# A change to a kernel

A Trainium2 kernel in raw Bass. Each change is traced through the code before it is run; then its result is given, and at the end why.

## The inputs

From the reference program:

~~~python
kernel_name = 'mk_decoder_postln_d1_seqx_r4_97d4a1'
~~~

The reference program's inputs, by name, type and shape:

~~~text
x: float32 [32, 128, 1024]
ctx_4096: float32 [32, 128, 1024]
L0_attn_wq: float32 [1024, 1024]
L0_attn_wk: float32 [256, 1024]
L0_attn_wv: float32 [256, 1024]
L0_attn_wo: float32 [1024, 1024]
L0_xattn_weight: float32 [128, 128, 3]
L0_ffn_A: float32 [8, 16, 1024]
L0_ffn_B: float32 [8, 1024, 16]
L0_ffn_Wr: float32 [8, 1024]
L0_ffn_br: float32 [8]
~~~

## The kernel

This version passes the check below. Parts that the changes do not touch are left out, as marked.

~~~python
from contextlib import ExitStack
import numpy as np
import concourse.bass as bass
from concourse import mybir
F32 = mybir.dt.float32
F32R = mybir.dt.float32r
ALU = mybir.AluOpType
ACT = mybir.ActivationFunctionType
AX = mybir.AxisListType
B, S, D = 32, 128, 1024
P = 128
KT = D // P
HEADS, KVH, DH = 32, 8, 32
NU = 2
NI = KVH // NU
NJ = HEADS // KVH
NC = NU * NJ
HALF = DH // 2
BANK = 512
KV = KVH * DH
NG = 3
SLOTS = NG * KT
R, H = 16, 8
HR = H * R
LOWW = HR + H
FFN_SCALE = float(H) * 2.0
LN_EPS = 1e-5
COS_EPS = 1e-8
MASKED = 1e30
TAPS = 3
CB = D // P
SIM_PAD = 16
SIM_TABLE = (0, 0, 1, 2, 2)
SB = 32
QB = S // SB
RUNS = [(-(-S * m // TAPS), S * (m + 1) // TAPS) for m in range(TAPS)]
EDGES = [RUNS[m][1] for m in range(TAPS - 1)]
TB = (3, 2, 1, 0)
assert [SIM_TABLE[2 * e + k] for e in range(2) for k in range(TAPS)] == \
    [(TAPS * c + k) // S for c in EDGES for k in range(TAPS)]
def after(t, per, k):
    return t * per + k
def arrivals(t, par):
    return (t - par) * (16 // 2) + 16
def wait(eng, sem, count):
    if isinstance(count, int) and count <= 0:
        return
    eng.wait_ge(sem, count)
def valid(t):
    return not isinstance(t, int) or 0 <= t < B
def at_step(t, n):
    return isinstance(t, int) and t == n
def steps(eng, step, first, last, lead, tail):
    lo, hi = first + lead, last - tail + 1
    assert lo % 2 == 0 and hi % 2 == 0
    for t in range(first, lo):
        step(t, t % 2)
    with eng.Fori(lo // 2, hi // 2) as i:
        step(i * 2, 0)
        step(i * 2 + 1, 1)
    for t in range(hi, last + 1):
        step(t, t % 2)
def later_weights(weights):
    lo = weights[:, NG * KT * BANK:2 * NG * KT * BANK]
    both = weights[:].rearrange("p (l m) -> p l m", l=2)
    rest = KT * D + D
    return (both[:, :, 0:KT * D].rearrange("p l (t n) -> p l t n", t=KT),
            both[:, :, KT * D:rest],
            lo[:, rest:rest + 2 * TAPS * P].rearrange("p (l n) -> p l n", l=2))
def build(nc, xT, x, ctx_in, wqkv, wo, wx, wa, wb, br, rope, mask, ident, out):
    ot_dram = nc.dram_tensor("ot_scratch", [B, P, D], F32, kind="Internal").ap()
    cs_dram = nc.dram_tensor("cs_scratch", [B, 2, D], F32, kind="Internal").ap()
    p_dram = nc.dram_tensor("p_scratch", [2, NU, P, QB, QB, NI, SB], F32, kind="Internal").ap()
    q_dram = nc.dram_tensor("q_scratch", [2, NU, P, NI, NJ, SB], F32, kind="Internal").ap()
    sim_dram = nc.dram_tensor("sim_scratch", [B, len(SIM_TABLE), D + SIM_PAD], F32, kind="Internal").ap()
    with ExitStack() as both:
        weights = both.enter_context(nc.sbuf_tensor("weights", [P, 2 * NG * KT * BANK], F32R))
        raw = both.enter_context(nc.sbuf_tensor("raw", [P, 2, D], F32))
        halves = both.enter_context(nc.sbuf_tensor("halves", [P, 2, 2, KT, S], F32R))
        wo_ps = [both.enter_context(nc.psum_tensor(f"wo_ps{n}", [P, BANK], F32)) for n in range(2)]
        xn0 = both.enter_context(nc.sbuf_tensor("xn0", [P, D], F32))
        handoff = (
            xn0, [both.enter_context(nc.semaphore(f"xn_in{n}")) for n in range(2)],
            [both.enter_context(nc.semaphore(f"o_in{n}")) for n in range(2)],
            both.enter_context(nc.semaphore("o_hi")),
            both.enter_context(nc.semaphore("o_lo")),
            both.enter_context(nc.semaphore("wo_done")),
            [both.enter_context(nc.semaphore(f"ot_out{n}")) for n in range(NU)],
            both.enter_context(nc.semaphore("ot_read")),
            both.enter_context(nc.semaphore("sim_made")),
            both.enter_context(nc.semaphore("sim_out")),
# ... lines 92 to 97 left out
def part1(nc, ctx, weights, raw, halves, wo_ps, handoff, xT, ctx_in, wqkv, wo, wx, wb,
          rope, mask, ident, x, ot_dram, cs_dram, sim_dram, p_dram, q_dram):
    def sb(name, shape, dt=F32):
        return ctx.enter_context(nc.sbuf_tensor(name, shape, dt))
    def ps(name):
        return ctx.enter_context(nc.psum_tensor(name, [P, BANK], F32))
    def sem(name):
        return ctx.enter_context(nc.semaphore(name))
# ... lines 106 to 123 left out
    pexp = sb("pexp", [P, 2, BANK])
    psum_row = sb("psum_row", [P, 2, NI])
    prec = sb("prec", [P, 2, NI])
    pn = sb("pn", [P, 2, BANK])
    blocks = sb("blocks", [P, NU, QB, QB, NI, SB])
    pt = sb("pt", [P, NU, NJ, QB, NI, SB])
    ot = sb("ot", [P, NU, BANK])
    ctx_t = sb("ctx_t", [P, (CB + 1) * S])
    sq = sb("sq", [P, D])
    nb = sb("nb", [P, D])
    csum = sb("csum", [P, 2, CB])
    qkv_ps = wo_ps
    s_ps = [ps(f"s_ps{i}") for i in range(NI)]
    turn_ps = ps("turn_ps")
    pv_ps = ps("pv_ps")
    consts_in = sem("consts_in")
    w_in = [sem(f"w_in{n}") for n in range(4)]
    w_hi = sem("w_hi")
    w_lo = sem("w_lo")
    set_up = sem("set_up")
    x_in = [sem("x_in0"), sem("x_in1")]
    c_in = sem("c_in")
    x_hi = sem("x_hi")
    x_lo = sem("x_lo")
    qkv_done = sem("qkv_done")
    rope_read = sem("rope_read")
    roped = sem("roped")
    k_turned = sem("k_turned")
    kt_in = sem("kt_in")
    q_turned = sem("q_turned")
    q_out = [sem(f"q_out{u}") for u in range(NU)]
    qt_in = [sem(f"qt_in{u}") for u in range(NU)]
    scored = sem("scored")
    masked = sem("masked")
    expd = sem("expd")
    inverted = sem("inverted")
    scaled = sem("scaled")
    v_in = sem("v_in")
    turned = sem("turned")
    p_out = [sem(f"p_out{u}") for u in range(NU)]
    p_in = [sem(f"p_in{u}") for u in range(NU)]
    pv_done = sem("pv_done")
    sq_done = sem("sq_done")
    nb_done = sem("nb_done")
    summed = sem("summed")
    cs_out = sem("cs_out")
    held = sem("held")
    later_in = [sem(f"later_in{n}") for n in range(3)]
    later_hi = sem("later_hi")
    later_lo = [sem("later_lo_dve"), sem("later_lo_pool")]
    cs_in = sem("cs_in")
    cs_edge = sem("cs_edge")
    root = sem("root")
    cos_step = sem("cos_step")
    LAST = B + 1
    LEAD, TAIL = 4, 4
    PERIOD = SLOTS // NC
    AHEAD = 4
    BEHIND = 2
    SCORE_AT, LAST_SCORE_AT = 8, 5
    MOVES = 16 * QB
    SENT = 16 * 2
    STAGES = 4
    WK = 2
    GP = KT // WK
    PIECES = NG * GP
    HD = D // 2
    block = ctx.enter_context(nc.Block())
    def chunk(c):
        u, j = divmod(c, NC // NU)
        return u, TB[j], (TB[j] + 1) * SB
    def stage(n):
        u, i = divmod(n % STAGES, NI // WK)
        return blocks[:, u, i * 2:(i + 1) * 2].rearrange("p k j i q -> p k (j i q)")
    def w_piece(n, part):
        return w_sb[:, part, n // GP, (n % GP) * WK:(n % GP + 1) * WK, :]
    wo_sb, wb_sb, wx_sb = later_weights(weights)
    LATER = KT + 2
    BY_POOL = (1, 4, 8, 9)
    landing = [raw[:, 1], ctx_t[:, 0:D], sq[:]]
    def lands(n):
        return n % 3 if n < KT + 1 else 1
    def later_parts(n):
        src = landing[lands(n)]
        if n < KT:
            return [(src, wo_sb[:, 0, n], wo_sb[:, 1, n])]
        if n == KT + 1:
            return [(src, wb_sb[:, 0], wb_sb[:, 1])]
        return [(src[:, 0:TAPS * P], wx_sb[:, 0], wx_sb[:, 1])]
    def later_done(eng, n):
        by = n in BY_POOL
        wait(eng, later_lo[by], sum((m in BY_POOL) == by for m in range(n + 1)))
    QD = D // 4
    sqs, nbs, norm = nb[:, 0:QD + 1], nb[:, QD + 1:2 * QD + 1], nb[:, 2 * QD + 1:3 * QD + 2]
    own, right, ot_last = kept
    @block.sync
    def _(sp):
        def load_x(t, par):
            wait(sp, x_lo, after(t - 2, 2, 2))
            sp.dma_start(xraw[:, par], xT[t]).then_inc(x_in[par], 16)
        def load_ctx(t):
            wait(sp, sq_done, after(t - 1, 1, 1))
            wait(sp, nb_done, after(t - 1, 2, 2))
            first = ctx_in[t, 0, 0:1]
            sp.dma_start(ctx_t[:], bass.AP(tensor=first.tensor, offset=first.offset,
                                           ap=[[CB * S, P], [1, (CB + 1) * S]])).then_inc(c_in, 16)
        def move_v(t, par):
            wait(sp, pv_done, after(t - 2, NU, NU))
            wait(sp, rope_read, after(t, NG, 1))
            sp.dma_start(v_t[:, par], v_new[:]).then_inc(v_in, 16)
        def send_q(t, par, u):
            wait(sp, q_turned, after(t, NU, u + 1))
            sp.dma_start(q_dram[par, u], qb[u].rearrange("p (i j q) -> p i j q", i=NI, j=NJ)).then_inc(q_out[u], 16)
        def fetch_q(t, par, u):
            wait(sp, scored, after(t - 1, NU, u + 1))
            wait(sp, q_out[u], after(t, 16, 16))
            for i in range(NI):
                dst = qt[i * DH:(i + 1) * DH, u].rearrange("p (b n) -> p b n", b=QB)
                src = q_dram[par, u, :, i].rearrange("(b d) j q -> d b (j q)", b=QB)
                sp.dma_start(dst, src).then_inc(qt_in[u], 16)
        def send_p(a, par, u, part):
            keys, rows = ((slice(0, QB), slice(2, QB)), (slice(0, 2), slice(0, 2)))[part]
            wait(sp, turned, after(a, NC, NJ * u + 2 * part + 2))
            sp.dma_start(p_dram[par, u, :, keys, rows], blocks[:, u, keys, rows]).then_inc(p_out[u], 16)
        def fetch_p(a, par, u):
            if at_step(a, 0):
                sp.wait_ge(set_up, 2)
            wait(sp, pv_done, after(a - 1, NU, u + 1))
            wait(sp, p_out[u], after(a, SENT, SENT))
            for kb in range(QB):
                src = p_dram[par, u, :, kb, kb:].rearrange("(j k) b i q -> k j b i q", j=NJ)
                sp.dma_start(pt[kb * SB:(kb + 1) * SB, u, :, kb:], src).then_inc(p_in[u], 16)
        def load_later(n):
            if n == 0:
                wait(sp, x_lo, 2 * B)
            elif n == 1:
                wait(sp, sq_done, B)
                wait(sp, nb_done, 2 * B)
            elif n == 2:
                wait(sp, sq_done, B)
            else:
                later_done(sp, max(m for m in range(n) if lands(m) == lands(n)))
            dst, arrived = landing[lands(n)], later_in[lands(n)]
            if n < KT:
                sp.dma_start(dst, wo[:, n, :]).then_inc(arrived, 16)
            elif n == KT + 1:
                sp.dma_start(dst, wb).then_inc(arrived, 16)
            else:
                sp.dma_start(dst[:, 0:TAPS * P], wx).then_inc(arrived, 16)
        def load_o(t):
            wait(sp, x_lo, 2 * (B - 1 + t))
            if t == 1:
                later_done(sp, KT - 2)
            for u in range(NU):
                wait(sp, ot_out[u], after(t, 16, 16))
            sp.dma_start(raw[:, t], ot_dram[t]).then_inc(o_in[t], 16)
        def load_sums():
            sums = cs_dram[0, 0, 0:1]
            sp.wait_ge(cs_out, 16 * B)
            sp.wait_ge(summed, B)
            for dst, at, width in ((sqs, 0, QD + 1), (nbs, D, QD)):
                sp.dma_start(dst, bass.AP(tensor=sums.tensor, offset=sums.offset + at,
                                          ap=[[2 * D, B], [QD, 4], [1, width]])).then_inc(cs_in, 16)
        def store_zeros():
            sp.wait_ge(set_up, 1)
            for row in range(2):
                sp.dma_start(sim_dram[:, row, 0:1], zero[0:B, :],
                             allow_slow_non_contiguous=True).then_inc(sim_out, 16)
        def store_own():
            sp.wait_ge(sim_made, 1)
            sp.dma_start(sim_row(sim_dram, 2, 0), own).then_inc(sim_out, 16)
        sp.dma_start(xraw[:, 0], xT[0]).then_inc(x_in[0], 16)
        for n in range(PIECES):
            wait(sp, w_lo, n - STAGES + 1)
            sp.dma_start(stage(n), wqkv[n // GP, :, (n % GP) * WK:(n % GP + 1) * WK, :]).then_inc(w_in[n % STAGES], 16)
            if n == GP + 1:
                sp.dma_start(rope_t[:], rope).then_inc(consts_in, 16)
                sp.dma_start(mask_t[:], mask).then_inc(consts_in, 16)
                sp.dma_start(id_t[:], ident).then_inc(consts_in, 16)
        load_x(1, 1)
        load_ctx(0)
        store_zeros()
        def step(t, par):
            a, b = t - 1, t - 2
            if at_step(t, 0):
                load_x(2, 0)
                send_q(0, 0, 0)
                fetch_q(0, 0, 0)
            if valid(b):
                send_p(b, par, 1, 1)
            if valid(a):
                send_q(a, 1 - par, 1)
            if valid(t + 1):
                load_ctx(t + 1)
            if at_step(t, B - 1):
                load_later(0)
                load_later(1)
                load_o(0)
            if at_step(t, B):
                load_sums()
                load_later(5)
                load_later(6)
            if valid(b):
                fetch_p(b, par, 1)
            if valid(a):
                fetch_q(a, 1 - par, 1)
            if valid(b):
                wait(sp, ot_read, after(b, NU, 1))
                sp.dma_start(ot_dram[b, :, 0:BANK], ot[:, 0]).then_inc(ot_out[0], 16)
            if at_step(t, LAST):
                store_own()
            if at_step(t, B):
                load_later(7)
                load_later(8)
                load_o(1)
                wait(sp, q_out[1], 16 * B)
                sp.dma_start(xn0[:], x[0]).then_inc(xn_in[0], 16)
            if at_step(t, B - 1):
                load_later(2)
            if valid(t + 2) and not at_step(t, 0):
                load_x(t + 2, par)
            if valid(a):
                send_p(a, 1 - par, 0, 0)
            if valid(t):
                wait(sp, sq_done, after(t, 1, 1))
                wait(sp, summed, after(t, 1, 1))
                sums = cs_dram[t, 0, 0:1]
                sp.dma_start(bass.AP(tensor=sums.tensor, offset=sums.offset, ap=[[CB, P], [D, 2], [1, CB]]),
                             csum[:]).then_inc(cs_out, 16)
            if valid(a):
                send_p(a, 1 - par, 0, 1)
            if at_step(t, B - 1):
                load_later(3)
            if at_step(t, B):
                load_later(9)
            if at_step(t, B - 1):
                load_later(4)
            if valid(t) and not at_step(t, 0):
                send_q(t, par, 0)
            if valid(a):
                fetch_p(a, 1 - par, 0)
            if valid(t) and not at_step(t, 0):
                fetch_q(t, par, 0)
            if valid(b) and not at_step(b, B - 1):
                wait(sp, ot_read, after(b, NU, 2))
                sp.dma_start(ot_dram[b, :, BANK:D], ot[:, 1]).then_inc(ot_out[1], 16)
            if valid(t):
                move_v(t, par)
            if valid(a):
                send_p(a, 1 - par, 1, 0)
        steps(sp, step, 0, LAST, LEAD, TAIL)
        sp.wait_ge(ot_out[0], 16 * B)
        sp.wait_ge(ot_out[1], 16 * (B - 1))
    @block.tensor
    def _(pe):
        def project(t, par, g, k):
            if g == 0 and k == 0:
                wait(pe, x_lo, after(t, 2, 2))
            if k == 0:
                wait(pe, rope_read, after(t, NG, g - 1))
            if isinstance(t, int) and t == 0 and k % WK == 0:
                pe.wait_ge(w_lo, g * GP + k // WK + 1)
            for n, (xl, wl) in enumerate(((0, 0), (0, 1), (1, 0))):
                mm = pe.matmul(qkv_ps[(par + g) % 2][:], xs[:, par, xl, k], w_sb[:, wl, g, k],
                               start=(k == 0 and n == 0), stop=(k == KT - 1 and n == 2))
            if k == KT - 1:
                mm.then_inc(qkv_done, 1)
        def turn_k(t, par):
            wait(pe, roped, after(t, NG, 1))
            wait(pe, kt_in, after(t - 1, 1, 1))
            for u in range(NU):
                mm = pe.transpose(turn_ps[:, u * P:(u + 1) * P], rot1[:, par, KV + u * P:KV + (u + 1) * P], id_t[:])
            mm.then_inc(k_turned, 1)
        def score(a, par, u):
            wait(pe, qt_in[u], after(a, 16 * NI, 16 * NI))
            wait(pe, kt_in, after(a, 1, 1))
            wait(pe, masked, after(a, NC, NJ * u))
            for c in range(u * NJ, (u + 1) * NJ):
                _, tb, w = chunk(c)
                for i in range(NI):
                    rows = slice(i * DH, (i + 1) * DH)
                    mm = pe.matmul(s_ps[i][:, tb * P:tb * P + w], qt[rows, u, tb * P:(tb + 1) * P],
                                   kt[rows, par, u * P:u * P + w], start=True, stop=True,
                                   tile_position=(i * DH, 0))
            mm.then_inc(scored, 1)
        def weigh(a, par, u):
            wait(pe, p_in[u], after(a, MOVES, MOVES))
            if u == 0:
                wait(pe, v_in, after(a, 16, 16))
            wait(pe, ot_read, after(a, NU, u))
            for i in range(NI):
                g = NI * u + i
                mm = pe.matmul(pv_ps[32 * i:32 * i + 32, :].rearrange("d (j b q) -> d j b q", j=NJ, b=QB),
                               v_t[:, par, g * DH:(g + 1) * DH],
                               pt[:, u, :, :, i], start=True, stop=True,
                               tile_position=(0, 32 * i))
            mm.then_inc(pv_done, 1)
        def project_out(n, k):
            if n == 0 and k == 0:
                wait(pe, o_lo, 2)
            if n == 0:
                later_done(pe, k)
            if k == 0:
                wait(pe, rope_read, after(B - 1, NG, n + 2))
            for m, (ol, wl) in enumerate(((0, 0), (0, 1), (1, 0))):
                mm = pe.matmul(wo_ps[n][:], halves[:, 0, ol, k], wo_sb[:, wl, k, n * BANK:(n + 1) * BANK],
                               start=(k == 0 and m == 0), stop=(k == KT - 1 and m == 2))
            if k == KT - 1:
                mm.then_inc(wo_done, 1)
        def step(t, par):
            a, b = t - 1, t - 2
            if at_step(t, 0):
                for s in range(SLOTS):
                    if s == 2 * KT:
                        pe.wait_ge(consts_in, 48)
                        turn_k(0, 0)
                    project(0, 0, s // KT, s % KT)
                for k in range(AHEAD):
                    project(1, 1, 0, k)
                return
            burst = LAST_SCORE_AT if at_step(t, B) else SCORE_AT
            for s in range(SLOTS):
                if valid(b):
                    if s % (NJ * PERIOD) == burst:
                        weigh(b, par, s // (NJ * PERIOD))
                if valid(a):
                    if s % (NJ * PERIOD) == burst:
                        score(a, 1 - par, s // (NJ * PERIOD))
                if valid(t):
                    if s == 20:
                        turn_k(t, par)
                    if not (at_step(t, 1) and s < AHEAD):
                        project(t, par, s // KT, s % KT)
                if at_step(t, B) and s % PERIOD > 0:
                    project_out(s % PERIOD - 1, s // PERIOD)
        steps(pe, step, 0, LAST, LEAD, TAIL)
    @block.vector
    def _(dve):
        def rotate(t, par, g):
            r = (par + g) % 2
            src, width = qkv_ps[r], KV if g == 0 else BANK
            tab = rope_t[:, 1 if g == 0 else 0]
            heads = width // DH
            wait(dve, qkv_done, after(t, NG, g + 1))
            wait(dve, roped, after(t, NG, g - 1))
            if g == 2:
                wait(dve, k_turned, after(t, 1, 1))
            q3 = src[:, 0:width].rearrange("p (h d) -> p h d", d=DH)
            o1 = rot1[:, r, 0:width].rearrange("p (h d) -> p h d", d=DH)
            o2 = rot2[:, r, 0:width].rearrange("p (h d) -> p h d", d=DH)
            cos = tab[:, 0, 0].unsqueeze(1).broadcast_to([P, heads, DH])
            dve.tensor_tensor(o1, q3, cos, ALU.mult)
            sin = tab[:, 1, 0].rearrange("p (z d) -> p z d", z=2).unsqueeze(1).broadcast_to([P, heads, 2, HALF])
            first = src[:, HALF:HALF + 1]
            swapped = bass.AP(tensor=first.tensor, offset=first.offset,
                              ap=[list(first.ap[0]), [DH, heads], [-HALF, 2], [1, HALF]])
            ins = dve.tensor_tensor(o2.rearrange("p h (z d) -> p h z d", z=2), swapped, sin, ALU.mult)
            if g == 0:
                wait(dve, v_in, after(t, 16, 0))
                ins = dve.tensor_copy(v_new[:], src[:, KV:2 * KV])
            ins.then_inc(rope_read, 1)
        def mask_min(a, c):
            u, tb, w = chunk(c)
            wait(dve, scored, after(a, NU, u + 1))
            wait(dve, expd, after(a, NC, c - 1))
            dve.sem_inc(held)
            for i in range(NI):
                ins = dve.tensor_tensor_reduce(sm[:, c % 2, i * P:i * P + w], s_ps[i][:, tb * P:tb * P + w],
                                               mask_t[:, P - w:P], 1.0, 3e38, ALU.add, ALU.min, smin[:, c % 2, i:i + 1])
            ins.then_inc(masked, 1)
        def invert(a, c):
            wait(dve, expd, after(a, NC, c + 1))
            wait(dve, scaled, after(a, NC, c - 1))
            dve.reciprocal(prec[:, c % 2], psum_row[:, c % 2]).then_inc(inverted, 1)
        def turn_q(t, u):
            wait(dve, roped, after(t, NG, 2 + u))
            wait(dve, q_out[u], after(t, 16, 0))
            dve.transpose(qb[u].rearrange("p (i j q) -> p i j q", i=NI, j=NJ), qn[u].rearrange("p (j i d) -> p i j d", j=NJ, i=NI)).then_inc(q_turned, 1)
        def turn_p(a, c):
            u, tb, w = chunk(c)
            wait(dve, scaled, after(a, NC, c + 1))
            if c % NJ == 0:
                wait(dve, p_out[u], after(a, SENT, 0))
            probs = pn[:, c % 2].rearrange("p (i b k) -> p b i k", i=NI, b=QB)
            dve.transpose(blocks[:, u, 0:tb + 1, tb], probs[:, 0:tb + 1]).then_inc(turned, 1)
        def low_later(n):
            dve.wait_ge(later_hi, n + 1)
            for src, hi, lo in later_parts(n):
                ins = dve.tensor_tensor(lo, src, hi.bitcast(F32), ALU.subtract)
            ins.then_inc(later_lo[0], 1)
        def sum_neighbours(t):
            wait(dve, nb_done, after(t, 2, 2))
            wait(dve, cs_out, after(t, 16, 0))
            dve.tensor_reduce(csum[:, 1], nb[:].rearrange("p (j s) -> p j s", s=S), AX.X, ALU.add).then_inc(summed, 1)
        def invert_norms():
            dve.wait_ge(root, 1)
            dve.tensor_scalar(norm, norm, COS_EPS, None, ALU.max).then_inc(cos_step, 1)
            dve.wait_ge(cos_step, 1)
            dve.reciprocal(norm, norm).then_inc(cos_step, 1)
        def cosine(m):
            value, total = ((own, sqs[:, 0:QD]), (right, nbs))[m]
            if m == 0:
                dve.wait_ge(o_lo, 2)
            dve.wait_ge(cos_step, 2 + m)
            dve.tensor_tensor(value, norm[:, 0:QD], norm[:, m:QD + m], ALU.mult).then_inc(cos_step, 1)
            dve.wait_ge(cos_step, 3 + m)
            dve.tensor_tensor(value, value, total, ALU.mult).then_inc(sim_made, 1)
        for n in range(PIECES):
            dve.wait_ge(w_hi, n + 1)
            dve.tensor_tensor(w_piece(n, 1), stage(n), w_piece(n, 0).bitcast(F32), ALU.subtract).then_inc(w_lo, 1)
            if n == 2 * GP - 1:
                dve.wait_ge(consts_in, 48)
                rotate(0, 0, 0)
            if n == PIECES - 2:
                rotate(0, 0, 1)
        def step(t, par):
            a, b = t - 1, t - 2
            if at_step(t, 0):
                dve.wait_ge(x_hi, 2)
                dve.tensor_tensor(xs[:, 1, 1], xraw[:, 1], xs[:, 1, 0].bitcast(F32), ALU.subtract).then_inc(x_lo, 2)
                turn_q(0, 0)
                return
            for p in range(NC):
                if p == 0 and valid(a):
                    rotate(a, 1 - par, 2)
                if p == 0 and valid(b):
                    invert(b, NC - 1)
                    turn_p(b, NC - 2)
                    turn_p(b, NC - 1)
                if p == 0 and valid(a):
                    turn_q(a, 1)
                if p == NJ and valid(a):
                    invert(a, NJ - 1)
                if p == NJ and valid(t):
                    rotate(t, par, 1)
                if p == NJ and valid(a):
                    turn_p(a, NJ - 2)
                    turn_p(a, NJ - 1)
                if p == NJ and valid(t):
                    turn_q(t, 0)
                if valid(a):
                    mask_min(a, p)
                if p == 1 and valid(t):
                    rotate(t, par, 0)
                if p % NJ > 0 and valid(a):
                    invert(a, p - 1)
                if at_step(t, 1) and p == 0:
                    sum_neighbours(0)
                if p == 3 and valid(t):
                    sum_neighbours(t)
                if p % NJ >= BEHIND and valid(a):
                    turn_p(a, p - BEHIND)
                if at_step(t, B - 1) and p in (4, 7):
                    low_later((p - 4) // 3 * 2)
                if at_step(t, B) and p == 0:
                    low_later(3)
                if at_step(t, B) and p == 3:
                    dve.wait_ge(cs_in, 32)
                    edge = sqs[:, QD:QD + 1]
                    dve.tensor_scalar(edge, edge, 0.0, None, ALU.max).then_inc(cs_edge, 1)
                if at_step(t, B) and p in (3, 4, 5):
                    low_later(p + 2)
            if at_step(t, LAST):
                invert_norms()
                cosine(0)
                cosine(1)
        steps(dve, step, 0, LAST, LEAD, TAIL)
    @block.scalar
    def _(act):
        def high_x(t, par):
            wait(act, x_in[par], arrivals(t, par))
            wait(act, qkv_done, after(t - 2, NG, NG))
            nc.scalar.copy(xs[:, par, 0], xraw[:, par]).then_inc(x_hi, 1)
        def square(t):
            wait(act, c_in, after(t, 16, 16))
            wait(act, cs_out, after(t, 16, 0))
            for j in range(CB):
                cols = slice(j * S, (j + 1) * S)
                ins = nc.scalar.activation(sq[:, cols], ctx_t[:, cols], ACT.Square, accum_out=csum[:, 0, j:j + 1])
            ins.then_inc(sq_done, 1)
        def copy_k(t, par):
            wait(act, k_turned, after(t, 1, 1))
            wait(act, scored, after(t - 2, NU, NU))
            nc.scalar.copy(kt[:, par], turn_ps[:, 0:KV]).then_inc(kt_in, 1)
        def exponent(a, c):
            w = chunk(c)[2]
            wait(act, masked, after(a, NC, c + 1))
            wait(act, scaled, after(a, NC, c - 1))
            wait(act, inverted, after(a, NC, c - 1))
            for i in range(NI):
                ins = nc.scalar.activation(pexp[:, c % 2, i * P:i * P + w], sm[:, c % 2, i * P:i * P + w],
                                           ACT.Exp, bias=smin[:, c % 2, i:i + 1], scale=-1.0,
                                           accum_out=psum_row[:, c % 2, i:i + 1])
            ins.then_inc(expd, 1)
        def read_ot(a, u):
            wait(act, pv_done, after(a, NU, u + 1))
            if at_step(a, B - 1) and u == 1:
                act.wait_ge(o_lo, 2)
            else:
                wait(act, ot_out[u], after(a, 16, 0))
            nc.scalar.copy(ot_last if at_step(a, B - 1) and u == 1 else ot[:, u], pv_ps[:]).then_inc(ot_read, 1)
        def high_later(n):
            act.wait_ge(qkv_done, after(B - 1, NG, min(n // (KT // 2), 2) + 1))
            parts = later_parts(n)
            arrived = [m for m in range(n + 1) if lands(m) == lands(n)]
            act.wait_ge(later_in[lands(n)], 16 * sum(len(later_parts(m)) for m in arrived))
            for src, hi, _ in parts:
                ins = nc.scalar.copy(hi, src)
            ins.then_inc(later_hi, 1)
        high_x(0, 0)
        for n in range(PIECES):
            act.wait_ge(w_in[n % STAGES], 16 * (n // STAGES + 1))
            nc.scalar.copy(w_piece(n, 0), stage(n)).then_inc(w_hi, 1)
        def take_root():
            act.wait_ge(cs_in, 16 * 2)
            act.wait_ge(cs_edge, 1)
            nc.scalar.activation(norm, sqs, ACT.Sqrt).then_inc(root, 1)
        def high_out(t):
            act.wait_ge(o_in[t], 16)
            act.wait_ge(qkv_done, after(B - 2 + t, NG, NG))
            nc.scalar.copy(halves[:, t, 0].rearrange("p t s -> p (t s)"), raw[:, t]).then_inc(o_hi, 1)
        def step(t, par):
            a, b = t - 1, t - 2
            if at_step(t, 0):
                copy_k(0, 0)
                high_x(1, 1)
                square(0)
                return
            if valid(t):
                square(t)
            for p in range(NC):
                if p == 2 and valid(t + 1):
                    high_x(t + 1, 1 - par)
                if p == 1 and valid(b):
                    read_ot(b, 0)
                if p == 5 and valid(b):
                    read_ot(b, 1)
                if p == 6 and valid(t):
                    copy_k(t, par)
                if valid(a):
                    exponent(a, p)
                if at_step(t, B - 1):
                    if p == 2:
                        high_out(0)
                    if p in (3, 4):
                        high_later(p - 3)
                    if p in (6, 7):
                        high_later(p - 4)
                if at_step(t, B):
                    if p == 0:
                        high_later(4)
                    if p in (2, 3, 4, 5):
                        high_later(p + 3)
                    if p == 6:
                        high_out(1)
                    if p == 7:
                        high_later(9)
            if at_step(t, B):
                take_root()
        steps(act, step, 0, LAST, LEAD, TAIL)
    @block.gpsimd
    def _(pool):
        def low_x(t, par, half):
            k = slice(half * KT // 2, (half + 1) * KT // 2)
            wait(pool, x_hi, after(t, 1, 1))
            pool.tensor_tensor(xs[:, par, 1, k], xraw[:, par, k], xs[:, par, 0, k].bitcast(F32),
                               ALU.subtract).then_inc(x_lo, 1)
        def neighbour(t, half):
            lo, hi = half * HD, (half + 1) * HD
            wait(pool, c_in, after(t, 16, 16))
            wait(pool, summed, after(t - 1, 1, 1))
            pool.tensor_tensor(nb[:, lo:hi], ctx_t[:, lo:hi], ctx_t[:, lo + S:hi + S], ALU.mult).then_inc(nb_done, 1)
        def add_k(t, par):
            r = par % 2
            wait(pool, rope_read, after(t, NG, 1))
            wait(pool, k_turned, after(t - 1, 1, 1))
            pool.tensor_tensor(rot1[:, r, KV:2 * KV], rot1[:, r, 0:KV], rot2[:, r, 0:KV], ALU.add).then_inc(roped, 1)
        def add_q(t, par, u):
            r = (par + 1 + u) % 2
            wait(pool, rope_read, after(t, NG, 2 + u))
            wait(pool, q_turned, after(t - 1, NU, u + 1))
            pool.tensor_tensor(qn[u], rot1[:, r], rot2[:, r], ALU.add).then_inc(roped, 1)
        def scale(a, c):
            w = chunk(c)[2]
            wait(pool, inverted, after(a, NC, c + 1))
            wait(pool, turned, after(a, NC, c - 1))
            pool.tensor_tensor(pn[:, c % 2].rearrange("p (i s) -> p i s", i=NI)[:, :, 0:w],
                               pexp[:, c % 2].rearrange("p (i s) -> p i s", i=NI)[:, :, 0:w],
                               prec[:, c % 2].unsqueeze(2).broadcast_to([P, NI, w]), ALU.mult).then_inc(scaled, 1)
        pool.memset(zero[:], 0.0).then_inc(set_up, 1)
        pool.memset(pt[:], 0.0).then_inc(set_up, 1)
        low_x(0, 0, 0)
        low_x(0, 0, 1)
        def low_later(n):
            pool.wait_ge(later_hi, n + 1)
            for src, hi, lo in later_parts(n):
                ins = pool.tensor_tensor(lo, src, hi.bitcast(F32), ALU.subtract)
            ins.then_inc(later_lo[1], 1)
        def low_out(t, half):
            cols = slice(half * HD, (half + 1) * HD)
            pool.wait_ge(o_hi, t + 1)
            hi, lo = (halves[:, t, part].rearrange("p t s -> p (t s)")[:, cols] for part in range(2))
            pool.tensor_tensor(lo, raw[:, t, cols], hi.bitcast(F32), ALU.subtract).then_inc(o_lo, 1)
        def step(t, par):
            a, b = t - 1, t - 2
            if at_step(t, 0):
                add_k(0, 0)
                add_q(0, 0, 0)
                neighbour(0, 0)
                neighbour(0, 1)
                return
            for p in range(NC):
                if p == 3 and valid(t):
                    add_k(t, par)
                if p == 0 and valid(a):
                    add_q(a, 1 - par, 1)
                if p == 0 and valid(b):
                    scale(b, NC - 1)
                if p > 0 and valid(a):
                    scale(a, p - 1)
                if p == 4 and valid(t):
                    add_q(t, par, 0)
                if p in (2, 3) and valid(t + 1):
                    low_x(t + 1, 1 - par, p - 2)
                if at_step(t, 1) and p == 1:
                    neighbour(1, 0)
                    neighbour(1, 1)
                if p in (5, 7) and valid(t + 1):
                    neighbour(t + 1, (p - 5) // 2)
                if at_step(t, B - 1):
                    if p in (3, 4):
                        low_out(0, p - 3)
                    if p == 6:
                        low_later(1)
                if at_step(t, B) and p in (2, 5):
                    low_later(4 * (p // 3 + 1))
            if at_step(t, LAST):
                low_out(1, 0)
                low_out(1, 1)
                low_later(9)
        steps(pool, step, 0, LAST, LEAD, TAIL)
def sim_row(sim_dram, n, shift):
    row = sim_dram[0, n, 0:1]
    return bass.AP(tensor=row.tensor, offset=row.offset + shift,
                   ap=[[len(SIM_TABLE) * (D + SIM_PAD), B], [D // 4, 4], [1, D // 4]])
def part2(nc, ctx, weights, raw, halves, wo_ps, handoff, x, wa, br, ident, ot_dram, sim_dram, out):
    def sb(name, shape, dt=F32):
        return ctx.enter_context(nc.sbuf_tensor(name, shape, dt))
    def ps(name):
        return ctx.enter_context(nc.psum_tensor(name, [P, BANK], F32))
    def sem(name):
        return ctx.enter_context(nc.semaphore(name))
    wo_sb, wb_sb, wx_sb = later_weights(weights)
    wx_sb = wx_sb.rearrange("p l (k o) -> p l k o", k=TAPS)
    PB = 3
    oraw, os_t = raw, halves
    xn0, xn_in, o_in, o_hi, o_lo, wo_done, ot_out, ot_read, sim_made, sim_out, kept = handoff
    _, right, ot_last = kept
    xn = (xn0, sb("xn1", [P, D]))
    yz = sb("yz", [P, 2, D])
    y3 = sb("y3", [P, D])
    x1 = sb("x1", [P, 2, D + 2])
    att = sb("att", [P, TAPS, D])
    prod = sb("prod", [P, PB, BANK])
    prods = sb("prods", [P, PB, 2, BANK], F32R)
    late = sb("late", [P, 2, 2, D])
    xt = sb("xt", [P, KT, S])
    wa_t = sb("wa_t", [P, KT * LOWW])
    br_t = sb("br_t", [P, H])
    id_t = sb("id2_t", [P, P])
    logit = sb("logit", [P, H])
    nmax = sb("nmax", [P, 1])
    gate = sb("gate", [P, H])
    gsum = sb("gsum", [P, 1])
    grec = sb("grec", [P, 1])
    gated = sb("gated", [P, HR])
    lt = sb("lt", [P, 2, S], F32R)
    power = sb("power", [P, 1])
    stats = [sb(f"stats{n}", [P, 2, 6]) for n in range(3)]
    mv = [sb(f"mv{n}", [P, 2]) for n in range(3)]
    var = [sb(f"var{n}", [P, 1]) for n in range(3)]
    rstd = [sb(f"rstd{n}", [P, 1]) for n in range(3)]
    nmean = [sb(f"nmean{n}", [P, 1]) for n in range(3)]
    shift = [sb(f"shift{n}", [P, 1]) for n in range(3)]
# ... lines 808 to 837 left out
    LAST = B + 2
    LEAD, TAIL = 6, 5
    UNITS = 2 * TAPS
    SLOTS2 = 2 * KT
    CONV_AT = (9, 11, 13, 15, 17, 20)
    FIRST_CONV_AT = (11, 13, 15, 17, 19, 20)
    LOWCHAIN = 2
    def ffn_place(t):
        return wo_ps if at_step(t, B - 2) else ffn_ps
    def conv_at(t):
        return FIRST_CONV_AT if at_step(t, 0) else CONV_AT
    block = ctx.enter_context(nc.Block())
    @block.sync
    def _(sp):
        def load_o(t, par):
            wait(sp, o_lo, after(t - 2, 2, 2))
            sp.dma_start(oraw[:, par], ot_dram[t]).then_inc(o_in[par], 16)
        def load_xn(t, par):
            wait(sp, added[0], after(t - 2, 2, 2))
            sp.dma_start(xn[par][:], x[t]).then_inc(xn_in[par], 16)
        def load_att(t, h):
            cols = slice(h * BANK, (h + 1) * BANK)
            wait(sp, prod_done, after(t - 1, UNITS, TAPS * (h + 1)))
            for (first, last), row in zip(RUNS, (0, 2, 3)):
                sp.dma_start(att[first:last, :, cols],
                             sim_dram[t, row, cols].unsqueeze(0).unsqueeze(0).broadcast_to([last - first, TAPS, BANK])
                             ).then_inc(att_in[h], 16)
            rows = sim_dram[t, 0:TAPS, cols]
            both_edges = bass.AP(tensor=rows.tensor, offset=rows.offset, ap=[[2 * (D + SIM_PAD), 2]] + [list(d) for d in rows.ap])
            sp.dma_start(att[EDGES[0]:EDGES[1] + 1:EDGES[1] - EDGES[0], :, cols], both_edges).then_inc(att_in[h], 16)
# ... lines 868 to 873 left out
        def step(t, par):
# ... lines 875 to 884 left out
            if valid(t + 1):
                load_xn(t + 1, 1 - par)
            if valid(t) and not at_step(t, 0):
                load_att(t, 0)
            if valid(t - 3):
                wait(sp, normed[2], after(t - 3, 1, 1))
                sp.dma_start(out[t - 3], res[:, 1 - par]).then_inc(stored[1 - par], 16)
            if valid(t) and not at_step(t, 0):
                load_att(t, 1)
        steps(sp, step, 0, LAST, LEAD, TAIL)
        for par in range(2):
            sp.wait_ge(stored[par], 16 * B // 2)
    @block.tensor
    def _(pe):
        def project(t, par, n, k):
            if n == 0 and k == 0:
                wait(pe, o_lo, after(t, 2, 2))
            if k == 0:
                wait(pe, added[0], after(t - 1, 2, n + 1))
            for m, (ol, wl) in enumerate(((0, 0), (0, 1), (1, 0))):
                mm = pe.matmul(wo_ps[n][:], os_t[:, par, ol, k], wo_sb[:, wl, k, n * BANK:(n + 1) * BANK],
                               start=(k == 0 and m == 0), stop=(k == KT - 1 and m == 2))
            if k == KT - 1:
                mm.then_inc(wo_done, 1)
        def convolve(t, m):
            h, k = divmod(m, TAPS)
            wait(pe, prod_lo, after(t, UNITS, m + 1))
            if k == 0:
                wait(pe, added[1], after(t - 1, 2, h + 1))
            for n, (wl, xl) in enumerate(((0, 0), (1, 0), (0, 1))):
                mm = pe.matmul(conv_ps[h][:], wx_sb[:, wl, k], prods[:, m % PB, xl],
                               start=(k == 0 and n == 0), stop=(k == TAPS - 1 and n == 2))
            mm.then_inc(conv_done, 1)
        def turn_x2(t, par, n):
# ... lines 919 to 921 left out
            if at_step(t, B - 2):
                pe.wait_ge(added[0], 2 * (B - 1) + n + 1)
            else:
                last = t - 2 if at_step(t, B - 1) else t - 1
                wait(pe, added[2], after(last, 2, n + 1))
            for k in range(NJ):
# ... lines 928 to 930 left out
        def reduce_rank(t):
            wait(pe, xt_in, after(t, 2, 2))
            for k in range(KT):
                mm = pe.matmul(ffn_place(t)[0][:, 0:LOWW], xt[:, k], wa_t[:, k * LOWW:(k + 1) * LOWW],
                               start=(k == 0), stop=(k == KT - 1))
            mm.then_inc(low_done, 1)
        def turn_low(t):
            wait(pe, gated_done, after(t, 1, 1))
            pe.transpose(ffn_place(t)[1][:, 0:S], gated[:], id_t[:]).then_inc(low_turned, 1)
        def expand(t):
            wait(pe, lt_lo, after(t, 1, 1))
            for n in range(2):
                for m, (ll, wl) in enumerate(((0, 0), (0, 1), (1, 0))):
                    mm = pe.matmul(ffn_place(t)[n][:], lt[:, ll], wb_sb[:, wl, n * BANK:(n + 1) * BANK],
                                   start=(m == 0), stop=(m == 2))
                mm.then_inc(ffn_done, 1)
        def step(t, par):
            o, c, f, z = t, t - 1, t - 2, t - 3
            for s in range(SLOTS2):
# ... lines 950 to 958 left out
                if valid(f):
                    if s in (11, 12):
                        turn_x2(f, par, s - 11)
                    if s == 14:
                        reduce_rank(f)
                if valid(o) and not at_step(o, 0):
                    project(o, par, s // KT, s % KT)
        steps(pe, step, 0, B - 1, LEAD, TAIL - 3)
# ... lines 967 to 984 left out
    def _(dve):
# ... lines 986 to 988 left out
        def add(t, par, n, half):
# ... lines 990 to 996 left out
            elif n == 1:
# ... lines 998 to 1000 left out
                ins = dve.tensor_tensor(dst, conv_ps[half][:], x1[:, par, 1 + half * BANK:1 + (half + 1) * BANK], ALU.add)
            else:
                wait(dve, ffn_done, after(t, 2, half + 1))
                wait(dve, normed[2], after(t - 1, 1, 1))
# ... lines 1005 to 1007 left out
        def count(t, n, half):
            src = y3 if n == 2 else yz[:, n]
            dve.wait_ge(added[n], after(t, 2, half + 1))
            dve.bn_stats(stats[n][:, half], src[:, half * BANK:(half + 1) * BANK]).then_inc(counted[n], 1)
        def average(t, n):
            dve.wait_ge(counted[n], after(t, 2, 2))
            dve.sem_inc(held)
            dve.bn_aggr(mv[n][:], stats[n][:]).then_inc(averaged[n], 1)
            dve.wait_ge(averaged[n], after(t, 1, 1))
            dve.tensor_scalar(nmean[n][:], mv[n][:, 0:1], -1.0, None, ALU.mult)
            dve.tensor_scalar(var[n][:], mv[n][:, 1:2], LN_EPS, None, ALU.add).then_inc(var_done[n], 1)
        def multiply(t, par, m):
            h, k = divmod(m, TAPS)
            if k == 0:
                wait(dve, att_in[h], after(t, 64, 64))
            wait(dve, prod_lo, after(t, UNITS, m - PB + 1))
            if m == 0:
                dve.wait_ge(normed[0], after(t, 1, 1))
            dve.tensor_tensor(prod[:, m % PB], att[:, k, h * BANK:(h + 1) * BANK],
                              x1[:, par, h * BANK + k:h * BANK + k + BANK], ALU.mult).then_inc(prod_done, 1)
        def route(t):
            if at_step(t, 0):
                dve.wait_ge(consts_in, 48)
            wait(dve, low_done, after(t, 1, 1))
            dve.tensor_tensor(logit[:], ffn_place(t)[0][:, HR:LOWW], br_t[:], ALU.add).then_inc(low_step, 1)
            dve.wait_ge(low_step, after(t, LOWCHAIN, 1))
            dve.tensor_reduce(nmax[:], logit[:], AX.X, ALU.max, negate=True).then_inc(gate_in, 1)
        def gate_low(t):
            wait(dve, gate_done, after(t, 1, 1))
            dve.reciprocal(grec[:], gsum[:]).then_inc(low_step, 1)
            dve.wait_ge(low_step, after(t, LOWCHAIN, 2))
            dve.scalar_tensor_tensor(gated[:].rearrange("p (h r) -> p h r", h=H),
                                     ffn_place(t)[0][:, 0:HR].rearrange("p (h r) -> p h r", h=H), grec[:],
                                     gate[:].unsqueeze(2).broadcast_to([P, H, R]),
                                     ALU.mult, ALU.mult).then_inc(gated_done, 1)
        def low_lt(t):
            wait(dve, lt_hi, after(t, 1, 1))
            dve.tensor_tensor(lt[:, 1], ffn_place(t)[1][:, 0:S], lt[:, 0].bitcast(F32), ALU.subtract).then_inc(lt_lo, 1)
# ... lines 1046 to 1084 left out
        def finish(t):
            for half in range(2):
                add(t, t % 2, 2, half)
                count(t, 2, half)
            average(t, 2)
# ... lines 1090 to 1115 left out
    def _(act):
        def high_o(t, par):
            wait(act, o_in[par], arrivals(t, par))
            wait(act, wo_done, after(t - 2, 2, 2))
            nc.scalar.copy(os_t[:, par, 0].rearrange("p t s -> p (t s)"), oraw[:, par]).then_inc(o_hi, 1)
        def high_prod(t, m):
            wait(act, prod_done, after(t, UNITS, m + 1))
            wait(act, conv_done, after(t, UNITS, m - PB + 1))
            nc.scalar.copy(prods[:, m % PB, 0], prod[:, m % PB]).then_inc(prod_hi, 1)
        def normalise1(t, par):
            wait(act, shifted[0], after(t, 1, 1))
            nc.scalar.activation(x1[:, par, 1:D + 1], yz[:, 0], ACT.Identity, bias=shift[0][:],
                                 scale=rstd[0][:]).then_inc(normed[0], 1)
        def normalise2(t, par):
            wait(act, shifted[1], after(t, 1, 1))
            nc.scalar.activation(x2[:, par], yz[:, 1], ACT.Identity, bias=shift[1][:],
                                 scale=rstd[1][:]).then_inc(normed[1], 1)
        def copy_x2(t, n):
            wait(act, x2_turned, after(t, 2, n + 1))
            wait(act, low_done, after(t - 1, 1, 1))
            nc.scalar.copy(xt[:, n * NJ:(n + 1) * NJ].rearrange("p t s -> p (t s)"),
                           ffn_place(t)[n][:]).then_inc(xt_in, 1)
        def gates(t):
            wait(act, gate_in, after(t, 1, 1))
            wait(act, gated_done, after(t - 1, 1, 1))
            nc.scalar.activation(gate[:], logit[:], ACT.Exp, bias=nmax[:], accum_out=gsum[:]).then_inc(gate_done, 1)
        def high_lt(t):
            wait(act, low_turned, after(t, 1, 1))
            wait(act, ffn_done, after(t - 1, 2, 2))
            nc.scalar.copy(lt[:, 0], ffn_place(t)[1][:, 0:S]).then_inc(lt_hi, 1)
        def normalise3(t, par):
            wait(act, shifted[2], after(t, 1, 1))
            wait(act, stored[par], arrivals(t, par) - 16)
            nc.scalar.activation(res[:, par], y3[:], ACT.Identity, bias=shift[2][:], scale=rstd[2][:]).then_inc(normed[2], 1)
        def step(t, par):
            c, f, z = t - 1, t - 2, t - 3
            early = not at_step(t, 0) and not at_step(t, 1)
            if valid(t + 1) and early:
                high_o(t + 1, 1 - par)
# ... lines 1155 to 1199 left out
    def _(pool):
        def low_o(t, par, half):
            cols = slice(half * D // 2, (half + 1) * D // 2)
            wait(pool, o_hi, after(t, 1, 1))
            hi, lo = (os_t[:, par, part].rearrange("p t s -> p (t s)")[:, cols] for part in range(2))
            pool.tensor_tensor(lo, oraw[:, par, cols], hi.bitcast(F32), ALU.subtract).then_inc(o_lo, 1)
        def invert_root(t, n):
            wait(pool, var_done[n], after(t, 1, 1))
            wait(pool, normed[n], after(t - 1, 1, 1))
            pool.tensor_tensor(rstd[n][:], var[n][:], power[:], ALU.pow).then_inc(rstd_done[n], 1)
            pool.wait_ge(rstd_done[n], after(t, 1, 1))
            pool.tensor_tensor(shift[n][:], nmean[n][:], rstd[n][:], ALU.mult).then_inc(shifted[n], 1)
        def low_prod(t, m):
            wait(pool, prod_hi, after(t, UNITS, m + 1))
            pool.tensor_tensor(prods[:, m % PB, 1], prod[:, m % PB], prods[:, m % PB, 0].bitcast(F32),
                               ALU.subtract).then_inc(prod_lo, 1)
        pool.wait_ge(set_up, 3)
        def step(t, par):
            c, f, z = t - 1, t - 2, t - 3
            early = not at_step(t, 0) and not at_step(t, 1)
            if valid(c):
                invert_root(c, 0)
# ... lines 1222 to 1251 left out
def rope_tables():
    inv = np.float32(1.0) / np.float32(10000.0) ** (np.arange(0, DH, 2, dtype=np.float32) / np.float32(DH))
    angle = np.arange(S, dtype=np.float32)[:, None] * inv[None, :].astype(np.float32)
    cos = np.concatenate([np.cos(angle)] * 2, axis=1)
    sin = np.concatenate([-np.sin(angle), np.sin(angle)], axis=1)
    scale = np.array([-float(DH) ** -0.5, 1.0])
    tab = scale[None, :, None, None] * np.stack([cos, sin], axis=1)[:, None]
    return np.ascontiguousarray(tab.astype(np.float32).reshape(S, 2, 2, 1, DH))
def kernel(**inputs):
# ... lines 1261 to 1284 left out
    args = [nc.dram_tensor(k, v.shape, mybir.dt.from_np(v.dtype), kind="ExternalInput").ap()
            for k, v in arrays.items()]
    out = nc.dram_tensor("out", (B, S, D), F32, kind="ExternalOutput").ap()
# ... lines 1288 to 1291 left out
~~~

## The check

Each version is built for the chip and then run in the instruction-level simulator with its race detector on. The run must end, and the outputs must be finite and agree with the reference within bounds. A version can fail by a data race, a semaphore race, a deadlock, NaN or inf, wrong values, a read of memory that it has not written, or a refusal by the build. The simulator fills memory that was never written with NaN and refuses most reads of bytes that still belong to an earlier tile. The race detector takes semaphore waits and drains, with what follows from them, as order. Queue order serves between TensorE's matmuls and transposes, except in the row-tile case below; on another engine it does not order a compute instruction's write after an earlier compute instruction's read, whatever the distance. It also counts as data races, when nothing orders them, two engines on one PSUM bank and 32-partition quadrant, reads included; two matmuls from different row tiles of one tiling mode into one bank and quadrant; and two Pool instructions in which different Q7 cores both read or both write the same 16 partitions, the cores being counted from each operand's start partition. A wait on an engine's compute instruction covers its earlier compute instructions. Most reads of SBUF or PSUM bytes last written under another tensor's name are refused, padding included.

## Change 1, to the kernel above

~~~diff
--- before.py
+++ after.py
@@ -180,7 +180,7 @@
     PERIOD = SLOTS // NC
     AHEAD = 4
     BEHIND = 2
-    SCORE_AT, LAST_SCORE_AT = 8, 5
+    SCORE_AT, FIRST_SCORE_AT, LAST_SCORE_AT = 8, 11, 5
     MOVES = 16 * QB
     SENT = 16 * 2
     STAGES = 4
@@ -309,6 +309,7 @@
                 load_x(2, 0)
                 send_q(0, 0, 0)
                 fetch_q(0, 0, 0)
+                move_v(0, 0)
             if valid(b):
                 send_p(b, par, 1, 1)
             if valid(a):
@@ -367,7 +368,7 @@
             if valid(b) and not at_step(b, B - 1):
                 wait(sp, ot_read, after(b, NU, 2))
                 sp.dma_start(ot_dram[b, :, BANK:D], ot[:, 1]).then_inc(ot_out[1], 16)
-            if valid(t):
+            if valid(t) and not at_step(t, 0):
                 move_v(t, par)
             if valid(a):
                 send_p(a, 1 - par, 1, 0)
@@ -441,7 +442,7 @@
                 for k in range(AHEAD):
                     project(1, 1, 0, k)
                 return
-            burst = LAST_SCORE_AT if at_step(t, B) else SCORE_AT
+            burst = LAST_SCORE_AT if at_step(t, B) else FIRST_SCORE_AT if at_step(t, 1) else SCORE_AT
             for s in range(SLOTS):
                 if valid(b):
                     if s % (NJ * PERIOD) == burst:
@@ -552,6 +553,8 @@
                     turn_p(b, NC - 1)
                 if p == 0 and valid(a):
                     turn_q(a, 1)
+                if p == 0 and valid(t):
+                    rotate(t, par, 0)
                 if p == NJ and valid(a):
                     invert(a, NJ - 1)
                 if p == NJ and valid(t):
@@ -563,13 +566,11 @@
                     turn_q(t, 0)
                 if valid(a):
                     mask_min(a, p)
-                if p == 1 and valid(t):
-                    rotate(t, par, 0)
                 if p % NJ > 0 and valid(a):
                     invert(a, p - 1)
-                if at_step(t, 1) and p == 0:
+                if at_step(t, 1) and p == 1:
                     sum_neighbours(0)
-                if p == 3 and valid(t):
+                if p == 3 and valid(t) and not at_step(t, 1) or at_step(t, 1) and p == 6:
                     sum_neighbours(t)
                 if p % NJ >= BEHIND and valid(a):
                     turn_p(a, p - BEHIND)
@@ -649,7 +650,7 @@
                 high_x(1, 1)
                 square(0)
                 return
-            if valid(t):
+            if valid(t) and not at_step(t, 1):
                 square(t)
             for p in range(NC):
                 if p == 2 and valid(t + 1):
@@ -662,6 +663,8 @@
                     copy_k(t, par)
                 if valid(a):
                     exponent(a, p)
+                if at_step(t, 1) and p == 3:
+                    square(1)
                 if at_step(t, B - 1):
                     if p == 2:
                         high_out(0)
@@ -729,14 +732,15 @@
             if at_step(t, 0):
                 add_k(0, 0)
                 add_q(0, 0, 0)
-                neighbour(0, 0)
-                neighbour(0, 1)
                 return
             for p in range(NC):
                 if p == 3 and valid(t):
                     add_k(t, par)
                 if p == 0 and valid(a):
                     add_q(a, 1 - par, 1)
+                if at_step(t, 1) and p == 0:
+                    neighbour(0, 0)
+                    neighbour(0, 1)
                 if p == 0 and valid(b):
                     scale(b, NC - 1)
                 if p > 0 and valid(a):
@@ -745,7 +749,7 @@
                     add_q(t, par, 0)
                 if p in (2, 3) and valid(t + 1):
                     low_x(t + 1, 1 - par, p - 2)
-                if at_step(t, 1) and p == 1:
+                if at_step(t, 1) and p == 4:
                     neighbour(1, 0)
                     neighbour(1, 1)
                 if p in (5, 7) and valid(t + 1):
~~~

### Trace

1. The hunks in order.
 - Constants: `FIRST_SCORE_AT` = 11 is added.
 - SP step 0: `move_v(0, 0)` goes up to just after `fetch_q(0, 0, 0)`; the old place skips t = 0. It touches `v_new`, `v_t[:, 0]`, `v_in`.
 - PE: `burst` is 11 at t = 1, moving `score(0, …)` (`s_ps`, `scored`).
 - DVE: `rotate(t, par, 0)` goes from p = 1, after two `mask_min` calls, to p = 0 before `mask_min(a, 0)`, in every step. It touches `qkv_ps[par]`, `rot1/rot2[:, par]`, `v_new`, `rope_read`.
 - DVE: `sum_neighbours(0)` goes to p = 1 and `sum_neighbours(1)` to p = 6 of step 1 (`nb`, `csum[:, 1]`, `summed`).
 - ACT: `square(1)` goes to p = 3 of step 1, after `exponent(0, 3)` (`ctx_t`, `sq`, `csum[:, 0]`, `sq_done`).
 - Pool: `neighbour(0, ·)` goes from step 0 to step 1 p = 0; `neighbour(1, ·)` goes from p = 1 to p = 4 (`nb`, `nb_done`).

2. Burst arithmetic. NC = 8, SLOTS = 24, PERIOD = 3, NJ·PERIOD = 12. With burst 11, `s % 12 == 11` holds at s = 11 and 23, giving u = 0 and 1. Both scores are issued, once each. `weigh` shares the test, but b = -1 at t = 1. LEAD = 4 and hi = 33 - 4 + 1 = 30, so t = 1 and t = 31 are literal and `at_step` works there; in the loop it is False and `valid` is True.

3. Does the earlier `rotate(t, par, 0)` overwrite data still being read? Its writes go to r = par, columns 0:256. The former user is `add_q(a, 1-par, 0)`, with r = (1-par+1) % 2 = par. The wait is `roped >= 3t - 1` = 3(t-1) + 2, which is that `add_q`. `add_k(a)` and `turn_k(a)` use slot 1-par. `v_new` is guarded by `v_in >= 16t`, all sixteen increments of each earlier `move_v`; successive moves are separated by that same rotation, so increments of two moves cannot mix. All uses are covered by semaphores, none by the old queue place.

4. PSUM. `rotate(t, ·, 0)` reads bank par after `qkv_done >= 3t + 1` (slot 7). Slots 8–15 write bank 1-par; slot 16 (g = 2) returns to bank par, and `project` waits there for `rope_read >= 3t + 1`, signalled by the `tensor_copy` that ends this rotation. A wait on it covers the two earlier reads. No engine pair shares the bank unordered.

5. Can the early rotation stall DVE for ever in a middle step, say t = 10? It needs `qkv_done` 31, `roped` 29 and `v_in` 160.
 - PE slots 0–7 wait for `x_lo` 22 (Pool step 9, p = 2, 3) and `rope_read` 29 (`rotate(9, ·, 1)`, step 9). No score precedes slot 8.
 - `v_in` 160 needs `move_v(9)` in SP step 9. Ahead of it stand `turned` through `after(8, 8, 4)`, `q_turned` 19, `summed` 10, `scored` 17 and `ot_read` 16. DVE, PE and ACT give these within step 9: `turn_p(8, 3)` and `turn_q(9, 0)` at p = 4, `sum_neighbours(9)` at p = 3, `read_ot(7, 1)` at p = 5.
 - `move_v(9)` itself waits for `pv_done` 16 (`weigh(7, 1)`, step 9 slot 20) and `rope_read` 28.
 Nothing in that chain comes from DVE step 10 behind the rotation.

6. The start: does `rotate(1, 1, 0)`, now ahead of `sum_neighbours(0)`, wait on SP while SP waits on `summed`? It needs `v_in` 16. SP step 0 issues `load_x(2)`, `send_q` (`q_turned` 1, DVE step 0), `fetch_q`, then `move_v(0, 0)` (`rope_read` 1, prologue). That precedes `load_ctx(1)` with its `nb_done` 2 and the store with its `summed` 1. At the old place a circle would stand: rotation → `move_v` → `summed` → DVE p = 1. The moved line removes it. `qkv_done` 4 comes at slot 7 of step 1, before the score at 11.

7. Pool step 1, p = 0: `add_q(0, 1, 1)` needs `rope_read` 3, from `rotate(0, 0, 2)`, first in DVE step 1. Then `neighbour(0, ·)` needs `c_in` 16, loaded before SP step 0, and raises `nb_done` to 2. `turn_q(0, 1)` needs `roped` 3, raised before the neighbours. DVE p = 1 runs `mask_min(0, 1)`, `invert(0, 0)` (`expd` 1), then `sum_neighbours(0)`. Since `square(1)` no longer precedes `exponent(0, 0)`, `expd` 1 does not need `cs_out` 16. That circle is absent.

8. `load_ctx(1)` waits for `sq_done` 1 and `nb_done` 2, so `ctx_t` has no remaining reader. The store of sums follows `summed` 1. `square(1)` at ACT p = 3 waits for `c_in` 32 and `cs_out` 16 before overwriting `csum[:, 0]`; `neighbour(1, ·)` waits for `c_in` 32 and `summed` 1 before overwriting `nb`. Data are ordered.

9. SP step 1: `load_ctx(2)` wants `sq_done` 2 and `nb_done` 4, and stands ahead of `fetch_q(0, 1, 1)`, which feeds `score(0, 1, 1)` at slot 23. Can either need that score?
 - ACT reaches `square(1)` after `exponent(0, 3)`, which uses u = 0 scores only.
 - Pool p = 4 runs `scale(0, 3)` (`inverted` 4, DVE p = 4), then `add_q(1, 1, 0)` (`rope_read` 5: `rotate(1, 1, 1)`, needing `qkv_done` 5 at slot 15), then `neighbour(1, ·)`.
 - DVE stops at `mask_min(0, 4)` for `scored` 2, past `invert(0, 3)` and that rotation; its `turn_q(1, 0)` needs `roped` 5, raised by `add_q` ahead of the neighbours.
 - PE slot 16 needs `rope_read` 4 and slot 20 needs `roped` 4 (`add_k(1)`, Pool p = 3) with `kt_in` 1.
 So slot 23 is reached and fed.

10. Pool p = 5 has `neighbour(2, 0)`, waiting for `summed` 2, now given at DVE p = 6. Ahead of it DVE needs `mask_min(0, 6)` (`expd` 5) and `invert(0, 5)` (`expd` 6, `scaled` 4). `exponent(0, 5)` needs `scaled` 4 and `inverted` 4. Pool gave `scaled` 4 at p = 4 and 5 at the head of p = 5. `turn_p(0, 4)` comes after the sum and needs only `scaled` 5. `sum_neighbours(1)` has `nb_done` 4 and `cs_out` 16 already. No circle.

11. Into step 2: SP's store wants `summed` 2 and `sq_done` 2, both from step 1; `move_v(1)` then gives `v_in` 32, which `rotate(2, 0, 0)` needs. Ahead of DVE's p = 6, `turn_q(1, 0)` asks only `q_out[0]` 16 and the `turn_p` calls ask `p_out` 0, both free of SP's later part. `square(2)` gets `cs_out` 32.

12. Scores at t = 1: `turn_k(1)` at slot 20 now precedes `score(0, 1, 1)`. It writes `turn_ps` after `kt_in` 1, and `copy_k(1)` fills `kt[:, 1]`, while the score reads `kt[:, 0]`. Different bytes.

13. Adjacent Pool work starts on partition 0 and writes disjoint tensors, so the cores match. All operands are old ones; no buffer grows. At t = 31, `rotate(31, 1, 0)` still precedes rotations 1 and 2, so `project_out`'s counts of `rope_read` keep their meaning; at t = 32 both `valid(t)` tests are False.

14. No fault was met. The riskiest access is the early `rotate` overwriting `v_new` at t = 1; `wait(dve, v_in, after(t, 16, 0))` with `move_v(0, 0)` issued ahead of `load_ctx(1)` closes both the order and the possible deadlock. The forecast is a pass.

Verdict before the run: it passes the check (chance of passing: 92 in 100).

### Result

The version passed the check.

## Why change 1 passed

A near version deadlocked:

~~~text
DeadlockException: Deadlock detected!
simulate(): machine quiescent with 44 timeline(s) still parked — deadlock:
  core 0 I-1897: parked on SemWait { wait: SyncWait { sync_type: semaphore, id: 140, ant_name: Some("v_in"), wait_mode: sem_ge_imm, wait_value: Some(16), wait_reg: None }, receive_overhead_ns: 7 }
  core 0 I-3021: parked on SemWait { wait: SyncWait { sync_type: semaphore, id: 150, ant_name: Some("cs_out"), wait_mode: sem_ge_imm, wait_value: Some(16), wait_reg: None }, receive_overhead_ns: 8 }
[cut]
~~~

From that version to this one:

~~~diff
--- before.py
+++ after.py
@@ -310,4 +310,5 @@
                 send_q(0, 0, 0)
                 fetch_q(0, 0, 0)
+                move_v(0, 0)
             if valid(b):
                 send_p(b, par, 1, 1)
@@ -368,5 +369,5 @@
                 wait(sp, ot_read, after(b, NU, 2))
                 sp.dma_start(ot_dram[b, :, BANK:D], ot[:, 1]).then_inc(ot_out[1], 16)
-            if valid(t):
+            if valid(t) and not at_step(t, 0):
                 move_v(t, par)
             if valid(a):
@@ -568,7 +569,7 @@
                 if p % NJ > 0 and valid(a):
                     invert(a, p - 1)
-                if at_step(t, 1) and p == 0:
+                if at_step(t, 1) and p == 1:
                     sum_neighbours(0)
-                if p == 3 and valid(t):
+                if p == 3 and valid(t) and not at_step(t, 1) or at_step(t, 1) and p == 6:
                     sum_neighbours(t)
                 if p % NJ >= BEHIND and valid(a):
@@ -650,5 +651,5 @@
                 square(0)
                 return
-            if valid(t):
+            if valid(t) and not at_step(t, 1):
                 square(t)
             for p in range(NC):
@@ -663,4 +664,6 @@
                 if valid(a):
                     exponent(a, p)
+                if at_step(t, 1) and p == 3:
+                    square(1)
                 if at_step(t, B - 1):
                     if p == 2:
@@ -730,6 +733,4 @@
                 add_k(0, 0)
                 add_q(0, 0, 0)
-                neighbour(0, 0)
-                neighbour(0, 1)
                 return
             for p in range(NC):
@@ -738,4 +739,7 @@
                 if p == 0 and valid(a):
                     add_q(a, 1 - par, 1)
+                if at_step(t, 1) and p == 0:
+                    neighbour(0, 0)
+                    neighbour(0, 1)
                 if p == 0 and valid(b):
                     scale(b, NC - 1)
@@ -746,5 +750,5 @@
                 if p in (2, 3) and valid(t + 1):
                     low_x(t + 1, 1 - par, p - 2)
-                if at_step(t, 1) and p == 1:
+                if at_step(t, 1) and p == 4:
                     neighbour(1, 0)
                     neighbour(1, 1)
~~~

The weakest place is `rotate(1, 1, 0)`, whose copy into `v_new` waits for `v_in` 16 and now precedes DVE's `sum_neighbours(0)`. The pass holds because `move_v(0, 0)` follows `fetch_q(0, 0, 0)` in SP step 0 and needs only `rope_read` 1, raised in the prologue.

In the near version `move_v(0, 0)` stood late in SP step 0, behind the store that waits for `summed` 1. That increment comes from `sum_neighbours(0)`, queued on DVE behind the rotation. The circle is `v_in` → `summed` → `v_in`. The parked wait on `v_in` 16 is likely that rotation. The wait on `cs_out` 16 is likely `square(1)`, then first in ACT's step 1: the blocked store never raises `cs_out`. The message names neither engine, and its list is cut.

The kernel before the change had the late `move_v` too, but ran `sum_neighbours(0)` at p = 0 and the rotation at p = 1, so `summed` 1 came first.

The rule: an engine that issues in order cannot pass a wait whose increment depends on its own later instruction. The code's waits give the circle; the Trainium skill's PSUM page gives strict FIFO for VectorE, and the message shows the stop. Moving only `move_v` into the near version is not run.

On a chip. No chip run of this version is shown, and a pass in the simulator leaves that open.

The trace in hindsight. The forecast was right. Step 6 decided it: it names the circle "rotation → `move_v` → `summed`" and the moved line that removes it. Step 7 rightly adds that `square(1)` must not precede `exponent(0, 0)` once the sum follows `invert(0, 0)`.

False words: step 7 has "`add_q(0, 1, 1)`", but 1 - par is 0 at t = 1, so the call is `add_q(0, 0, 1)`. Step 9 has "`fetch_q(0, 1, 1)`" and "`score(0, 1, 1)`", and step 12 repeats the latter; they are `fetch_q(0, 0, 1)` and `score(0, 0, 1)`. Step 11 has `turn_q(1, 0)` "asks only `q_out[0]` 16"; it also waits for `roped` 5, which step 9 supplies. Step 13 has adjacent Pool work that "writes disjoint tensors"; `neighbour(0, 0)` and `neighbour(0, 1)` are adjacent and both write `nb`, in different columns, and what makes the cores match is the common start on partition 0. The pass settles the deadlock doubts of steps 5 to 11 in the simulator.

To carry over. When an instruction with a semaphore wait moves earlier in an in-order queue, follow the awaited increment back through its issuing queue and check that nothing ahead of it there waits for an instruction the move has just pushed behind.
